# A change to a kernel

A Trainium2 kernel in Tile for eight cores. Each change is traced through the code before it is run; then its result is given, and at the end why.

## The inputs

From the reference program:

~~~python
kernel_name = 'mk_adaln_d1_jaxref_r8_829cce'
~~~

The reference program's inputs, by name, type and shape, before any split over the cores:

~~~text
L0_attn_x: bfloat16 [2, 512, 256]
L0_attn_Wq: bfloat16 [256, 256]
L0_attn_bq: bfloat16 [256]
L0_attn_Wk: bfloat16 [64, 256]
L0_attn_bk: bfloat16 [64]
L0_attn_Wv: bfloat16 [64, 256]
L0_attn_bv: bfloat16 [64]
L0_attn_Wo: bfloat16 [256, 256]
L0_attn_bo: bfloat16 [256]
L0_ffn_w_gate: bfloat16 [256, 8]
L0_ffn_w1: bfloat16 [8, 256, 1024]
L0_ffn_w2: bfloat16 [8, 1024, 256]
L0_c: bfloat16 [2, 256]
L0_wmod: bfloat16 [256, 1536]
~~~

## The kernel

This version passes the check below.

~~~python
import numpy as np
import ml_dtypes
from concourse import bass, mybir
BF = mybir.dt.bfloat16
F16 = mybir.dt.float16
F32 = mybir.dt.float32
U32 = mybir.dt.uint32
ALU = mybir.AluOpType
ACT = mybir.ActivationFunctionType
AX = mybir.AxisListType
ENG = mybir.EngineType
GROUPS = [list(range(8))]
ALL = ("core_a", "core_b", "hbm")
UNITS = [[0], [1], [2, 3], [4, 5], [6], [7]]
def input_shard_spec():
    return {
        "L0_attn_x": ("core_a", None, None),
        "L0_c": ("core_a", None),
        "L0_ffn_w1": (ALL, None, None),
        "L0_ffn_w2": (ALL, None, None),
    }
def _tables():
    inv = 1.0 / 10000.0 ** (np.arange(0, 8, 2, dtype=np.float64) / 8)
    ang = np.arange(512, dtype=np.float64)[:, None] * inv[None, :]
    c8 = np.concatenate([np.cos(ang), np.cos(ang)], -1)
    s8 = np.concatenate([-np.sin(ang), np.sin(ang)], -1)
    cs = np.concatenate([c8, s8], -1) * 8.0 ** -0.25
    kt = np.zeros((128, 65), np.float32)
    kt[:, 0:64] = cs.reshape(4, 128, 16).transpose(1, 0, 2).reshape(128, 64)
    kt[1, 64] = kt[4, 64] = -1.0
    own = np.zeros((8, 128, 28), np.float32)
    for r in range(8):
        own[r, :, 0:16] = cs[128 * (r % 4):128 * (r % 4) + 128]
        own[r, :, 16 + r] = 1.0
        own[r, :, 24 + r % 4] = 1.0
    p = np.arange(128)
    ident = np.eye(128)
    upper = (p[:, None] < p[None, :]).astype(np.float32)
    iota1 = np.broadcast_to(np.arange(1, 129), (128, 128))
    return own.reshape(1024, 28), kt, ident.astype(ml_dtypes.bfloat16), np.concatenate([upper, iota1], 1).astype(ml_dtypes.bfloat16)
def kernel(tc, ins, outs):
    nc = tc.nc
    out = outs[0]
    V, S, G, T = nc.vector, nc.scalar, nc.gpsimd, nc.tensor
    own_np, kt_np, id_np, cb_np = _tables()
    own_d = nc.inline_tensor(own_np, "own_tab")
    kt_d = nc.inline_tensor(kt_np, "rope_tab")
    id_d = nc.inline_tensor(id_np, "id_tab")
    cb_d = nc.inline_tensor(cb_np, "bf_tab")
    with tc.tile_pool(name="sb", bufs=1) as sb, tc.tile_pool(name="ps", bufs=1, space=bass.MemoryType.PSUM) as pp:
        def t(name, shape, dt=F32):
            return sb.tile(shape, dt, name=name)
        def pA(shape, dt=F32):
            return pp.tile(shape, dt, name="A", tag="A", bufs=3)
        def pB(shape, dt=F32):
            return pp.tile(shape, dt, name="B", tag="B", bufs=3)
        def pC(shape, dt=F32):
            return pp.tile(shape, dt, name="C", tag="C", bufs=1)
        def pO(shape, dt=F32):
            return pp.tile(shape, dt, name="O", tag="O", bufs=1)
        xa = t("xa", [128, 4, 256], BF)
        wkv = t("wkv", [128, 256], BF)
        wq = t("wq", [128, 2, 256], BF)
        cT = t("cT", [128, 2], BF)
        wm = t("wm", [128, 2, 1536], BF)
        ident = t("ident", [128, 128], BF)
        cb = t("cb", [128, 256], BF)
        ktab = t("ktab", [128, 65])
        owt = t("owt", [128, 28])
        xo = t("xo", [128, 256], BF)
        brow = t("brow", [1, 384], BF)
        bob = t("bob", [128, 256], BF)
        wo = t("wo", [128, 2, 256], BF)
        wg = t("wg", [128, 2, 8], BF)
        w1 = t("w1", [128, 2, 1024], BF)
        w2 = t("w2", [128, 8, 256], BF)
        x = ins["L0_attn_x"]
        nc.sync.dma_start(out=cT[:], in_=ins["L0_c"][0, :].rearrange("(k p) -> p k", p=128))
        nc.sync.dma_start(out=xa[:], in_=x[0, :, :].rearrange("(t p) f -> p t f", p=128))
        nc.sync.dma_start(out=ident[:], in_=id_d[:, :])
        nc.sync.dma_start(out=wm[:, :, 0:512], in_=ins["L0_wmod"][:, 0:512].rearrange("(k p) f -> p k f", p=128))
        nc.sync.dma_start(out=wq[:], in_=ins["L0_attn_Wq"][:, :].rearrange("(k p) f -> p k f", p=128))
        nc.sync.dma_start(out=brow[:, 0:256], in_=ins["L0_attn_bq"].rearrange("(a f) -> a f", a=1))
        nc.sync.dma_start(out=brow[:, 320:384], in_=ins["L0_attn_bv"].rearrange("(a f) -> a f", a=1))
        nc.sync.dma_start(out=ktab[:], in_=kt_d[:, :])
        nc.sync.dma_start(out=wm[:, :, 512:1536], in_=ins["L0_wmod"][:, 512:1536].rearrange("(k p) f -> p k f", p=128))
        nc.sync.dma_start(out=wo[:], in_=ins["L0_attn_Wo"][:, :].rearrange("(k p) f -> p k f", p=128))
        nc.sync.dma_start(out=wg[:], in_=ins["L0_ffn_w_gate"][:, :].rearrange("(k p) e -> p k e", p=128))
        nc.sync.dma_start(out=bob[:], in_=ins["L0_attn_bo"].rearrange("(a f) -> a f", a=1).to_broadcast([128, 256]))
        nc.sync.dma_start(out=cb[:], in_=cb_d[:, :])
        nc.sync.dma_start(out=w1[:], in_=ins["L0_ffn_w1"][0, :, :].rearrange("(k p) f -> p k f", p=128))
        nc.sync.dma_start(out=w2[:], in_=ins["L0_ffn_w2"][0, :, :].rearrange("(k p) f -> p k f", p=128))
        pidg = G.partition_id()
        upper = cb[:, 0:128]
        iota1 = cb[:, 128:256]
        sel = owt[:, 16:24]
        ones = t("ones", [128, 128], BF)
        kb = t("kb", [128, 4, 8, 32], BF)
        qb = t("qb", [128, 4, 8, 32], BF)
        kz = t("kz", [128, 8, 512], BF)
        qB = t("qB", [128, len(UNITS), 512], BF)
        m6 = t("m6", [128, 2, 2, 128], BF)
        R6 = t("R6", [128, 5, 128], BF)
        va = t("va", [128, 4, 8, 17], F16)
        b6 = t("b6", [1, 128], BF)
        mhalf = t("mhalf", [128, 4])
        tiny = t("tiny", [128, 2])
        en = t("en", [128, 2])
        sil = t("sil", [128, 2])
        shl = t("shl", [128, 2, 2], BF)
        st = t("st", [128, 4, 6])
        mv = t("mv", [128, 4, 2])
        ve = t("ve", [128, 4])
        sm = t("sm", [128, 5, 3])
        st4 = t("st4", [128, 4, 3])
        tab = t("tab", [128, 4, 16])
        tabo = t("tabo", [128, 16])
        xT = t("xT", [128, 2, 512], BF)
        xTo = t("xTo", [128, 2, 128], BF)
        mc = t("mc", [128, 2, 2])
        wT = t("wT", [128, 2, 384], BF)
        whl = t("whl", [128, 2, 2, 384], BF)
        w6h = t("w6h", [128, 384], BF)
        w6 = t("w6", [128, 384], BF)
        R6T = t("R6T", [128, 640], BF)
        k1 = t("k1", [128, 4, 8, 8])
        k2 = t("k2", [128, 4, 8, 8])
        q1 = t("q1", [128, 4, 8, 8])
        q2 = t("q2", [128, 4, 8, 8])
        qf = t("qf", [128, 256])
        v32 = t("v32", [128, 4, 64])
        qA = t("qA", [128, 2, 512], BF)
        mr = t("mr", [128, 1024])
        mr4 = mr[:].rearrange("p (a f) -> p a f", a=4)
        def mod_cols(ps, j, col):
            n = 0
            for k in range(2):
                for h in range(2):
                    T.matmul(ps[:, j:j + 1], wm[:, k, col:col + 128], shl[:, k, h:h + 1], start=(n == 0), stop=(n == 3))
                    n += 1
        gab = t("gab", [128, 2, 256])
        sgn = t("sgn", [128, 2, 256])
        r0 = t("r0", [128, 256])
        cb1 = t("cb1", [128, 256], BF)
        sbr = t("sbr", [128, 256], BF)
        woT = t("woT", [128, 2, 256], BF)
        w32 = t("w32", [128, 2, 256])
        wof = t("wof", [128, 2, 2, 256], BF)
        sc = t("sc", [128, 4])
        sbh = t("sbh", [128, 2, 2], BF)
        wgm = t("wgm", [128, 2, 8])
        wgh = t("wgh", [128, 2, 2, 8], BF)
        gcs = t("gcs", [128, 2, 8])
        wpt = pA([128, 512])
        def warm(n, c=4):
            for i in range(n):
                T.matmul(wpt[:, 0:c * 128].rearrange("p (a f) -> p a f", a=c), ones[:], ones[:].unsqueeze(1).to_broadcast([128, c, 128]), start=True, stop=True)
        def clip(a, src):
            G.tensor_scalar(sgn[:, a, :], mr4[:, src, :], 0.0, 0.5, ALU.is_ge, ALU.subtract)
            G.tensor_mul(gab[:, a, :], mr4[:, src, :], sgn[:, a, :])
            G.tensor_scalar(gab[:, a, :], gab[:, a, :], 0.125, 4.0, ALU.max, ALU.mult)
            G.tensor_mul(gab[:, a, :], gab[:, a, :], sgn[:, a, :])
        def mod_rest():
            clip(0, 0)
            for k in range(2):
                G.tensor_mul(w32[:, k, :], woT[:, k, :], gab[:, 0, :])
            G.tensor_copy(wof[:, 0, :, :], w32[:])
            G.tensor_sub(wof[:, 1, :, :], w32[:], wof[:, 0, :, :])
            G.tensor_mul(r0[:], gab[:, 0, :], bob[:])
            G.tensor_add(r0[:], r0[:], xo[:])
            G.tensor_scalar(cb1[:], mr4[:, 2, :], 1.0, None, ALU.add)
            G.tensor_copy(sbr[:], mr4[:, 1, :])
            clip(1, 3)
        with tc.manual_schedule(engines={ENG.PE, ENG.DVE, ENG.Activation, ENG.Pool}):
            V.memset(ones[:], 1.0)
            V.memset(tiny[:], 0.0)
            V.memset(m6[:].bitcast(F32), 0.0)
            V.memset(R6[:].bitcast(F32), 0.0)
            V.memset(b6[:], 0.0)
            V.memset(kb[:].bitcast(F32), 0.0)
            V.memset(b6[:, 0:3], 1.0)
            V.memset(qb[:].bitcast(F32), 0.0)
            G.dma_start(out=xo[:], in_=x[0, bass.ds((pidg % 4) * 128, 128), :])
            G.dma_start(out=owt[:], in_=own_d[bass.ds(pidg * 128, 128), :])
            G.memset(mhalf[:], -0.5)
            G.memset(kz[:, 0:4, :].bitcast(F32), 0.0)
            G.memset(kb[:, :, :, 24:25], 1.0)
            G.memset(va[:, :, :, 8:9], 1.0)
            S.activation(tiny[:], tiny[:], ACT.Exp)
            S.activation(en[:], cT[:], ACT.Exp, scale=-1.0)
            nc.scalar.dma_start(out=wkv[0:64, :], in_=ins["L0_attn_Wk"][:, :])
            nc.scalar.dma_start(out=wkv[64:128, :], in_=ins["L0_attn_Wv"][:, :])
            nc.scalar.dma_start(out=brow[:, 256:320], in_=ins["L0_attn_bk"].rearrange("(a f) -> a f", a=1))
            V.tensor_scalar(en[:], en[:], 1.0, None, ALU.add)
            V.reciprocal(en[:], en[:])
            V.tensor_mul(sil[:], cT[:], en[:])
            V.tensor_copy(shl[:, :, 0], sil[:])
            V.tensor_sub(shl[:, :, 1], sil[:], shl[:, :, 0])
            warm(6)
            warm(1, 2)
            xps = pB([128, 2, 4, 128], BF)
            for i in range(4):
                for k in range(2):
                    T.transpose(xps[:, k, i, :], xa[:, i, k * 128:(k + 1) * 128], ident[:])
            S.copy(xT[:], xps[:].rearrange("p k i q -> p k (i q)"))
            warm(1, 2)
            mps = pC([128, 4])
            for j in range(4):
                mod_cols(mps, j, j * 128)
            for i in range(4):
                V.bn_stats(st[:, i, :], xa[:, i, :])
            for i in range(4):
                V.bn_aggr(mv[:, i, :], st[:, i, :])
            V.tensor_scalar(ve[:], mv[:, :, 1], 1e-5, None, ALU.add)
            V.tensor_scalar(sm[:, 0:4, 1], mv[:, :, 0], -1.0, None, ALU.mult)
            V.tensor_copy(mc[:, 0, :], mps[:, 0:2])
            V.tensor_scalar(mc[:, 1, :], mps[:, 2:4], 1.0, None, ALU.add)
            mc6 = mc[:].rearrange("p a k -> p k a").unsqueeze(3).to_broadcast([128, 2, 2, 3])
            def m6v(h):
                return m6[:, h, :, 0:6].rearrange("p k (a r) -> p k a r", a=2)
            V.tensor_copy(m6v(0), mc6)
            V.tensor_sub(m6v(1), mc6, m6v(0))
            wps = pB([128, 2, 384], BF)
            for k in range(2):
                for q in range(2):
                    T.transpose(wps[:, k, q * 128:(q + 1) * 128], wq[:, q, k * 128:(k + 1) * 128], ident[:])
                T.transpose(wps[:, k, 256:384], wkv[:, k * 128:(k + 1) * 128], ident[:])
            ops = pO([128, 2, 128], BF)
            for k in range(2):
                T.transpose(ops[:, k, :], xo[:, k * 128:(k + 1) * 128], ident[:])
            for k in range(2):
                S.copy(wT[:, k, :], wps[:, k, :])
            S.copy(xTo[:], ops[:])
            warm(1, 2)
            w6p = pA([128, 384])
            for k in range(2):
                for h in range(2):
                    T.matmul(w6p[:], m6[:, h, k, :], wT[:, k, :], start=(h == 0 and k == 0), stop=False)
            T.matmul(w6p[:], b6[:], brow[:], start=False, stop=True)
            def whl_hi(cs):
                for k in range(2):
                    V.tensor_scalar(whl[:, 0, k, cs], wT[:, k, cs], mc[:, 1, k:k + 1], None, ALU.mult)
            def whl_lo(cs):
                for k in range(2):
                    V.scalar_tensor_tensor(whl[:, 1, k, cs], wT[:, k, cs], mc[:, 1, k:k + 1], whl[:, 0, k, cs], ALU.mult, ALU.subtract)
            ckv, cq = slice(256, 384), slice(0, 256)
            whl_hi(ckv)
            whl_lo(ckv)
            whl_hi(cq)
            G.tensor_tensor(sm[:, 0:4, 2], ve[:], mhalf[:], ALU.pow)
            G.tensor_tensor(sm[:, 0:4, 0], ve[:], sm[:, 0:4, 2], ALU.mult)
            R6v = R6[:, :, 0:6].rearrange("p t (a r) -> p t a r", a=2)
            for sl in (slice(0, 4), slice(4, 5)):
                if sl.start == 4:
                    G.tensor_tensor(st4[:], sm[:, 0:4, :], owt[:, 24:28].unsqueeze(2).to_broadcast([128, 4, 3]), ALU.mult)
                    G.tensor_tensor(st4[:, 0:2, :], st4[:, 0:2, :], st4[:, 2:4, :], ALU.add)
                    G.tensor_tensor(tab[:], ktab[:, 0:64].rearrange("p (t f) -> p t f", t=4), sm[:, 0:4, 2:3].to_broadcast([128, 4, 16]), ALU.mult)
                    G.tensor_tensor(sm[:, 4, :], st4[:, 0, :], st4[:, 1, :], ALU.add)
                G.tensor_copy(R6v[:, sl, :, 0:2], sm[:, sl, 0:2].unsqueeze(3).to_broadcast([128, sl.stop - sl.start, 2, 2]))
                G.tensor_sub(R6v[:, sl, :, 2], sm[:, sl, 0:2], R6v[:, sl, :, 0])
            G.tensor_tensor(tabo[:], owt[:, 0:16], sm[:, 4, 2:3].to_broadcast([128, 16]), ALU.mult)
            G.memset(kz[:, 4:8, :].bitcast(F32), 0.0)
            S.copy(w6h[:], w6p[:])
            V.scalar_tensor_tensor(w6[:], w6h[:], ktab[:, 64:65], w6p[:], ALU.mult, ALU.add)
            whl_lo(cq)
            rps = pC([128, 4, 128], BF)
            for i in range(4):
                T.transpose(rps[:, i, :], R6[:, i, :], ident[:])
            S.copy(R6T[:, 0:512], rps[:].rearrange("p t q -> p (t q)"))
            kvp = pB([128, 4, 128])
            qp = pB([128, 256])
            for h in range(2):
                for k in range(2):
                    for i in range(4):
                        T.matmul(kvp[:, i, :], xT[:, k, i * 128:(i + 1) * 128], whl[:, h, k, 256:384], start=(i == 0 and k == 0 and h == 0), stop=False, skip_group_check=True)
            for k in range(2):
                T.matmul(qp[:], xTo[:, k, :], whl[:, 0, k, 0:256], start=(k == 0), stop=False)
            for i in range(4):
                T.matmul(kvp[:, i, :], R6T[:, i * 128:(i + 1) * 128], w6[:, 256:384], start=False, stop=(i == 3), skip_group_check=True)
            rpo = pO([128, 128], BF)
            T.transpose(rpo[:], R6[:, 4, :], ident[:])
            S.copy(R6T[:, 512:640], rpo[:])
            for k in range(2):
                T.matmul(qp[:], xTo[:, k, :], whl[:, 1, k, 0:256], start=False, stop=False)
            T.matmul(qp[:], R6T[:, 512:640], w6[:, 0:256], start=False, stop=True)
            S.copy(qf[:], qp[:])
            wps2 = pC([128, 2, 256], BF)
            for k in range(2):
                for q in range(2):
                    T.transpose(wps2[:, k, q * 128:(q + 1) * 128], wo[:, q, k * 128:(k + 1) * 128], ident[:])
            S.copy(woT[:], wps2[:])
            rp = [pA([128, 512]), pA([128, 512])]
            def mod_rows(c):
                n = 0
                for k in range(2):
                    for h in range(2):
                        T.matmul(rp[c][:], shl[:, k, h:h + 1].to_broadcast([128, 128]), wm[:, k, 512 + c * 512:1024 + c * 512], start=(n == 0), stop=(n == 3))
                        n += 1
            mod_rows(0)
            cps = pC([128, 4])
            for j in range(4):
                mod_cols(cps, j, 768 + j * 128)
            kk = kvp[:, :, 0:64].rearrange("p t (g d) -> p t g d", g=8)
            qv = qp[:].rearrange("p (g i d) -> p i g d", g=8, i=4)
            qfv = qf[:].rearrange("p (g i d) -> p i g d", g=8, i=4)
            def ktb(a, b):
                return tab[:, :, a:b].unsqueeze(2).to_broadcast([128, 4, 8, b - a])
            def qtb(a, b):
                return tabo[:, a:b].unsqueeze(1).unsqueeze(1).to_broadcast([128, 4, 8, b - a])
            G.tensor_tensor(q2[:, :, :, 0:4], qfv[:, :, :, 4:8], qtb(8, 12), ALU.mult)
            G.tensor_tensor(q2[:, :, :, 4:8], qfv[:, :, :, 0:4], qtb(12, 16), ALU.mult)
            V.tensor_tensor(k1[:], kk, ktb(0, 8), ALU.mult)
            V.tensor_tensor(k2[:, :, :, 0:4], kk[:, :, :, 4:8], ktb(8, 12), ALU.mult)
            V.tensor_tensor(k2[:, :, :, 4:8], kk[:, :, :, 0:4], ktb(12, 16), ALU.mult)
            V.tensor_add(k1[:], k1[:], k2[:])
            V.tensor_copy(kb[:, :, :, 0:8], k1[:])
            S.copy(kb[:, :, :, 16:24], k1[:])
            V.tensor_tensor(q1[:], qv, qtb(0, 8), ALU.mult)
            V.tensor_sub(kb[:, :, :, 8:16], k1[:], kb[:, :, :, 0:8])
            h0, h1 = slice(0, 4), slice(4, 8)
            V.tensor_add(q1[:, :, h0, :], q1[:, :, h0, :], q2[:, :, h0, :])
            V.tensor_copy(qb[:, :, h0, 0:8], q1[:, :, h0, :])
            G.tensor_copy(qb[:, :, h0, 8:16], q1[:, :, h0, :])
            V.tensor_sub(qb[:, :, h0, 16:24], q1[:, :, h0, :], qb[:, :, h0, 0:8])
            G.tensor_add(q1[:, :, h1, :], q1[:, :, h1, :], q2[:, :, h1, :])
            G.tensor_copy(qb[:, :, h1, 0:8], q1[:, :, h1, :])
            G.tensor_copy(qb[:, :, h1, 8:16], q1[:, :, h1, :])
            G.tensor_sub(qb[:, :, h1, 16:24], q1[:, :, h1, :], qb[:, :, h1, 0:8])
            def k_transpose(gh):
                for i in range(4):
                    T.transpose(kps[gh][:, i, :], kb[:, i, gh * 4:gh * 4 + 4, :].rearrange("p g f -> p (g f)"), ident[:])
            def k_copy(g):
                j = g % 4
                S.copy(kz[32 * j:32 * j + 32, g, :], kps[g // 4][32 * j:32 * j + 32, :, :].rearrange("p i q -> p (i q)"))
            qps = {}
            def q_transpose(gh):
                qps[gh] = pB([128, 4, 128], BF)
                for i in range(4):
                    T.transpose(qps[gh][:, i, :], qb[:, i, gh * 4:gh * 4 + 4, :].rearrange("p g f -> p (g f)"), ident[:])
            S.copy(sc[:], cps[:])
            S.copy(mr[:, 0:512], rp[0][:])
            kps = [pC([128, 4, 128], BF), pO([128, 4, 128], BF)]
            k_transpose(0)
            mod_rows(1)
            q_transpose(0)
            k_transpose(1)
            k_copy(0)
            for i in range(4):
                S.activation(v32[:, i, :], kvp[:, i, 64:128], ACT.Copy, scale=sm[:, i, 2:3])
            S.copy(mr[:, 512:1024], rp[1][:])
            for g in (1, 2, 3):
                k_copy(g)
            for u in range(2):
                G.memset(qB[:, u, :].bitcast(F32), 0.0)
            G.tensor_copy(sbh[:, 0, :], sc[:, 0:2])
            G.tensor_scalar(sc[:, 2:4], sc[:, 2:4], 1.0, None, ALU.add)
            G.tensor_sub(sbh[:, 1, :], sc[:, 0:2], sbh[:, 0, :])
            G.tensor_tensor(wgm[:], wg[:], sc[:, 2:4].unsqueeze(2).to_broadcast([128, 2, 8]), ALU.mult)
            G.tensor_copy(wgh[:, 0, :, :], wgm[:])
            G.tensor_sub(wgh[:, 1, :, :], wgm[:], wgh[:, 0, :, :])
            V.tensor_copy(qA[:, 0, :], qps[0][:].rearrange("p i q -> p (i q)"))
            vv = v32[:].rearrange("p t (g d) -> p t g d", g=8)
            G.tensor_copy(va[:, :, :, 0:8], vv)
            G.tensor_sub(va[:, :, :, 9:17], vv, va[:, :, :, 0:8])
            G.memset(qB[:, 2:, :].bitcast(F32), 0.0)
            mod_rest()
        mx = t("mx", [128, 8, 4])
        at = t("at", [128, 8, 4, 8])
        NU = len(UNITS)
        atiles = [(u, g, i) for u, U in enumerate(UNITS) for g in U for i in range(4)]
        btiles = [(u, g, kt) for u, U in enumerate(UNITS) for g in U for kt in range(4)]
        ahl = t("ahl", [128, 2, 256], BF)
        atf = at[:].rearrange("p g i d -> p (g i d)")
        aT = t("aT", [128, 2, 2, 128], BF)
        tiles = {}
        def e_A(n):
            u, g, i = atiles[n]
            tiles["A", n] = ap = pA([128, 512])
            T.matmul(ap[:], qA[:, g // 4, i * 128:(i + 1) * 128], kz[:, g, :], start=True, stop=True)
        def e_R(n):
            u, g, i = atiles[n]
            V.tensor_reduce(mx[:, g, i:i + 1], tiles["A", n][:], AX.X, ALU.max)
        def e_N(u):
            g0, m = UNITS[u][0], len(UNITS[u])
            V.tensor_scalar(qb[:, :, g0:g0 + m, 24], mx[:, g0:g0 + m, :].rearrange("p g i -> p i g"), -1.0, None, ALU.mult)
        def e_T(u):
            g0, m = UNITS[u][0], len(UNITS[u])
            lo = 32 * (g0 % 4)
            tiles["T", u] = tp = pC([128, 4, 128], BF)
            for i in range(4):
                T.transpose(tp[lo:lo + 32 * m, i, :], qb[:, i, g0:g0 + m, :].rearrange("p g f -> p (g f)"), ident[:])
        def e_C(u):
            lo, hi = 32 * (UNITS[u][0] % 4), 32 * (UNITS[u][-1] % 4) + 32
            S.copy(qB[lo:hi, u, :], tiles["T", u][lo:hi, :, :].rearrange("p i q -> p (i q)"))
        def e_B(n):
            u, g, kt = btiles[n]
            tiles["B", n] = bp = pB([128, 512])
            T.matmul(bp[:], kz[:, g, kt * 128:(kt + 1) * 128], qB[:, u, :], start=True, stop=True)
        def e_E(n):
            u, g, kt = btiles[n]
            if kt == 0:
                tiles["P", g] = sb.tile([128, 4, 4, 128], F16, name="P", tag="P", bufs=3)
            S.activation(tiles["P", g][:, kt, :, :].rearrange("p i q -> p (i q)"), tiles["B", n][:], ACT.Exp)
        def e_P(n):
            u, g, kt = btiles[n]
            if g < 7:
                tiles["O", g] = pO([128, 4, 17])
                for i in range(4):
                    for kt in range(4):
                        T.matmul(tiles["O", g][:, i, :], tiles["P", g][:, kt, i, :], va[:, kt, g, :], start=(kt == 0), stop=(kt == 3))
                return
            if kt == 0:
                tiles["O", g] = pO([128, 4, 17])
            for i in range(4):
                T.matmul(tiles["O", g][:, i, :], tiles["P", g][:, kt, i, :], va[:, kt, g, :], start=(kt == 0 and i == 0), stop=(kt == 3 and i == 3), skip_group_check=True)
        def e_O(g):
            tiles["S", g] = sb.tile([128, 4, 17], F32, name="oS", tag="oS", bufs=8)
            S.copy(tiles["S", g][:], tiles["O", g][:])
        def e_Z(g):
            rc = sb.tile([128, 4], F32, name="rc", tag="rc", bufs=3)
            ol = sb.tile([128, 4, 8], F32, name="ol", tag="ol", bufs=3)
            if g < 7:
                oS = tiles["S", g]
                G.tensor_tensor(ol[:], oS[:, :, 0:8], oS[:, :, 9:17], ALU.add)
                V.reciprocal(rc[:], oS[:, :, 8])
                G.tensor_tensor(at[:, g, :, :], ol[:], rc[:].unsqueeze(2).to_broadcast([128, 4, 8]), ALU.mult)
            else:
                op = tiles["O", g]
                V.tensor_copy(ol[:], op[:, :, 9:17])
                V.reciprocal(rc[:], op[:, :, 8])
                V.tensor_tensor(ol[:], op[:, :, 0:8], ol[:], ALU.add)
                rcb = rc[:].unsqueeze(2).to_broadcast([128, 4, 8])
                V.tensor_tensor(at[:, g, :, :], ol[:], rcb, ALU.mult)
                V.tensor_tensor(ahl[:, 0, 224:256].rearrange("p (i d) -> p i d", i=4), ol[:], rcb, ALU.mult)
                V.tensor_sub(ahl[:, 1, 224:256], atf[:, 224:256], ahl[:, 0, 224:256])
            if g == 3 or g == 6:
                cs = slice(0, 128) if g == 3 else slice(128, 224)
                G.tensor_copy(ahl[:, 0, cs], atf[:, cs])
                G.tensor_sub(ahl[:, 1, cs], atf[:, cs], ahl[:, 0, cs])
        def e_q(_):
            q_transpose(1)
        def e_q2(_):
            V.tensor_copy(qA[:, 1, :], qps[1][:].rearrange("p i q -> p (i q)"))
        def e_K(g):
            k_copy(g)
        def e_G(_):
            tiles["G"] = gps = pC([128, 2, 8])
            n = 0
            for h in range(2):
                for k in range(2):
                    T.matmul(gps[:, 0, :], ones[:], wgh[:, h, k, :], start=(n == 0), stop=(n == 3))
                    n += 1
            n = 0
            for h in range(2):
                for k in range(2):
                    T.matmul(gps[:, 1, :], sbh[:, h, k:k + 1].to_broadcast([128, 128]), wg[:, k, :], start=(n == 0), stop=(n == 3))
                    n += 1
        def e_G2(_):
            S.copy(gcs[:], tiles["G"][:])
        def a_transpose(k):
            tiles["a", k] = tps = pC([128, 2, 128], BF)
            for h in range(2):
                T.transpose(tps[:, h, :], ahl[:, h, k * 128:(k + 1) * 128], ident[:])
        def e_a2(_):
            S.copy(aT[:, :, 0, :], tiles["a", 0][:])
        def out_proj(k):
            for h, hw in ((0, 0), (0, 1), (1, 0)):
                T.matmul(tiles["y"][:], aT[:, h, k, :], wof[:, hw, k, :], start=(k == 0 and h == 0 and hw == 0), stop=(k == 1 and h == 1))
        def e_Y(_):
            tiles["y"] = pA([128, 256])
            out_proj(0)
        tk = {}
        def task(name, eng, dur, deps, prio, fn, arg=0, take=None, free=()):
            tk[name] = [eng, dur, deps, prio, fn, arg, take, free]
        for n, (u, g, i) in enumerate(atiles):
            task(("A", n), "PE", 0.265, [("K", g)] + (["q2"] if g >= 4 else []), 1, e_A, n, take="A")
            task(("R", n), "DVE", 0.6, [("A", n)], 2, e_R, n, free=("A",))
            if n:
                tk[("A", n)][2].append(("A", n - 1))
        for u, U in enumerate(UNITS):
            last = max(n for n, a_ in enumerate(atiles) if a_[0] == u)
            task(("N", u), "DVE", 0.07, [("R", last)], 0, e_N, u)
            task(("T", u), "PE", 0.27, [("N", u)], 0, e_T, u, take="C")
            task(("C", u), "ACT", 0.45, [("T", u)], 0, e_C, u, free=("C",))
        for n, (u, g, kt) in enumerate(btiles):
            task(("B", n), "PE", 0.265, [("C", u)] + ([("B", n - 1)] if n else []), 2, e_B, n, take="B")
            task(("E", n), "ACT", 0.478, [("B", n)] + ([("E", n - 1)] if n else []), 2, e_E, n, take="P" if kt == 0 else None, free=("B",))
            if g < 7:
                if kt == 3:
                    task(("P", n), "PE", 0.44, [("E", n)], 3, e_P, n, take="O", free=("P",))
            else:
                task(("P", n), "PE", 0.115, [("E", n), "a2", ("C", NU - 1)] + ([("P", n - 1)] if kt else []), 3, e_P, n, take="O" if kt == 0 else None, free=("P",) if kt == 3 else ())
            if kt == 3:
                if g < 7:
                    task(("O", g), "ACT", 0.11, [("P", n)], 1, e_O, g, free=("O",))
                    task(("Z", g), "DVE", 0.1, [("O", g)], 3, e_Z, g)
                else:
                    task(("Z", g), "DVE", 0.45, [("P", n)], 3, e_Z, g)
        for g in range(8):
            task(("K", g), "ACT", 0.0 if g < 4 else 0.478, [], 1, e_K if g >= 4 else (lambda _: None), g, free=("O",) if g == 7 else ())
        task("q", "PE", 0.27, [("A", 3)], 1, e_q, take="B")
        task("q2", "DVE", 0.34, ["q", ("R", 5)], 1, e_q2, free=("B",))
        task("G", "PE", 0.22, ["q"], 1, e_G, take="C")
        task("G2", "ACT", 0.1, ["G"], 1, e_G2, free=("C",))
        task("a", "PE", 0.14, [("Z", 5), "G2"], 0, a_transpose, 0, take="C")
        task("a2", "ACT", 0.25, ["a"], 1, e_a2, free=("C",))
        task("y", "PE", 0.27, ["a2", ("R", 31)], 4, e_Y, take="A")
        free = {"PE": 0.0, "DVE": 0.4, "ACT": 2.0}
        slots = {"A": [0.0, 0.0, 0.0], "B": [0.0, 0.0, 0.0], "C": [0.0], "O": [], "P": [0.0, 0.0, 0.0]}
        fin_t, order, left = {}, [], dict(tk)
        while left:
            best = None
            for name, (eng, dur, deps, prio, fn, arg, take, fr) in left.items():
                if any(d not in fin_t for d in deps) or (take and not slots[take]):
                    continue
                lat = [fin_t[d] + (0.06 if tk[d][0] == eng else 0.2 if tk[d][0] == "PE" else 0.16) for d in deps]
                r = max([free[eng]] + lat + ([min(slots[take]) + 0.16] if take else []))
                key = (r if r > free[eng] + 0.13 else free[eng], prio, r)
                if best is None or key < best[0]:
                    best = (key, name, r)
            _, name, r = best
            eng, dur, deps, prio, fn, arg, take, fr = left.pop(name)
            if take:
                slots[take].remove(min(slots[take]))
            fin_t[name] = free[eng] = r + dur
            for f in fr:
                slots[f].append(r + dur)
            order.append((r, len(order), fn, arg))
        with tc.manual_schedule(engines={ENG.PE, ENG.DVE, ENG.Activation}):
            for _, _, fn, arg in order:
                fn(arg)
        a_transpose(1)
        V.tensor_copy(aT[:, :, 1, :], tiles["a", 1][:])
        out_proj(1)
        yp = tiles["y"]
        x1 = t("x1", [128, 256])
        V.tensor_tensor(x1[:], yp[:], r0[:], ALU.add)
        st2 = t("st2", [128, 6])
        mv2 = t("mv2", [128, 2])
        rs2 = t("rs2", [128, 1])
        V.bn_stats(st2[:], x1[:])
        V.bn_aggr(mv2[:], st2[:])
        V.tensor_scalar(rs2[:], mv2[:, 1:2], 1e-5, None, ALU.add)
        G.tensor_tensor(rs2[:], rs2[:], mhalf[:, 0:1], ALU.pow)
        xhl = t("xhl", [128, 2, 256], BF)
        S.copy(xhl[:, 0, :], x1[:])
        V.tensor_sub(xhl[:, 1, :], x1[:], xhl[:, 0, :])
        x1T = t("x1T", [128, 2, 2, 128], BF)
        for h in range(2):
            tps = pB([128, 2, 128], BF)
            for k in range(2):
                T.transpose(tps[:, k, :], xhl[:, h, k * 128:(k + 1) * 128], ident[:])
            (S.copy if h == 0 else V.tensor_copy)(x1T[:, h, :, :], tps[:])
        lp = pO([128, 8])
        n = 0
        for h, hw in ((0, 0), (0, 1), (1, 0)):
            for k in range(2):
                T.matmul(lp[:], x1T[:, h, k, :], wgh[:, hw, k, :], start=(n == 0), stop=(n == 5))
                n += 1
        pay = t("pay", [128, 264], BF)
        y2 = t("y2", [128, 256])
        nmean = t("nmean", [128, 1])
        lg = t("lg", [128, 8])
        m8 = t("m8", [128, 8])
        ix = t("ix", [128, 8], U32)
        ixf = t("ixf", [128, 1])
        with tc.manual_schedule(engines={ENG.DVE}):
            V.tensor_scalar(nmean[:], mv2[:, 0:1], -1.0, None, ALU.mult)
            V.tensor_tensor(y2[:], x1[:], cb1[:], ALU.mult)
            V.scalar_tensor_tensor(y2[:], cb1[:], nmean[:], y2[:], ALU.mult, ALU.add)
            V.scalar_tensor_tensor(lg[:], gcs[:, 0, :], nmean[:], lp[:], ALU.mult, ALU.add)
            V.scalar_tensor_tensor(lg[:], lg[:], rs2[:], gcs[:, 1, :], ALU.mult, ALU.add)
            V.max(m8[:], lg[:])
            V.scalar_tensor_tensor(pay[:, 0:256], y2[:], rs2[:], sbr[:], ALU.mult, ALU.add)
            V.max_index(ix[:], m8[:], lg[:])
            V.tensor_scalar(ixf[:], ix[:, 0:1], 1.0, None, ALU.add)
            V.tensor_scalar(pay[:, 256:264], iota1[:, 0:8], ixf[:], None, ALU.is_equal)
        nm = t("nm", [128, 1])
        gs = t("gs", [128, 1])
        ge = t("ge", [128, 8])
        V.tensor_scalar(nm[:], m8[:, 0:1], -1.0, None, ALU.mult)
        S.activation(ge[:], lg[:], ACT.Exp, bias=nm[:], accum_out=gs[:])
        S.activation(tiny[:], ge[:, 0:2], ACT.Gelu_apprx_tanh)
        V.reciprocal(gs[:], gs[:])
        gg = t("gg", [128, 256])
        V.tensor_scalar(gg[:], gab[:, 1, :], gs[:], None, ALU.mult)
        every = t("every", [128, 8, 264], BF)
        eo = t("eo", [128, 256], BF)
        eoa = t("eoa", [128, 8, 256], BF)
        fin = t("fin", [128, 256], BF)
        fina = t("fina", [128, 8, 256], BF)
        with tc.collective(replica_groups=GROUPS, shared_outs=[every[:], eoa[:], fina[:]], sems=3) as cc:
            s0, s1, s2 = cc.sems
            inc = cc.remote_dma_broadcast_einops(every[:], pay[:], remote_sem=s0, repeat="R p f -> S p R f")
            cc.wait_inc(s0, inc, acquire=[every[:]])
            man = tc.manual_schedule(engines={ENG.PE, ENG.DVE})
            man.__enter__()
            wpt2 = pA([128, 256])
            def warm2(n):
                for i in range(n):
                    T.matmul(wpt2[:], ones[:, 0:128], pay[:, 0:256], start=True, stop=True)
            warm2(16)
            ohs = t("ohs", [128, 8, 8])
            V.tensor_tensor(ohs[:], every[:, :, 256:264], sel.unsqueeze(1).to_broadcast([128, 8, 8]), ALU.mult)
            oh = every[:, :, 256:264]
            pos = pC([128, 8, 8])
            for r in range(7):
                nr = 7 - r
                T.matmul(pos[:, r + 1:8, :], ones[:, 0:128], every[:, r, 256:264].unsqueeze(1).to_broadcast([128, nr, 8]), start=(r == 0), stop=False, skip_group_check=True)
            T.matmul(pos[:], upper, oh, start=False, stop=True, skip_group_check=True)
            t2 = t("t2", [128, 8, 8])
            V.scalar_tensor_tensor(t2[:], pos[:], 1.0, ohs[:], ALU.add, ALU.mult)
            px = t("px", [128, 8])
            V.tensor_reduce(px[:], t2[:], AX.X, ALU.add)
            D = t("D", [128, 8, 128], BF)
            warm2(6)
            for r in range(8):
                V.tensor_scalar(D[:, r, :], iota1, px[:, r:r + 1], None, ALU.is_equal)
            t1 = t("t1", [128, 8, 8])
            V.scalar_tensor_tensor(t1[:], pos[:], 1.0, oh, ALU.add, ALU.mult)
            xdT = t("xdT", [128, 2, 128], BF)
            xd = [pA([128, 128]), pA([128, 128])]
            for r in range(8):
                for k in range(2):
                    T.matmul(xd[k][:], every[:, r, k * 128:(k + 1) * 128], D[:, r, :], start=(r == 0), stop=(r == 7))
            for k in range(2):
                (V.tensor_copy if k == 0 else S.copy)(xdT[:, k, :], xd[k][:])
            t3 = t("t3", [128, 8, 8])
            G.tensor_tensor(t3[:], t1[:].rearrange("p r e -> p e r"), sel.unsqueeze(1).to_broadcast([128, 8, 8]), ALU.mult)
            po8 = t("po8", [128, 8])
            V.tensor_reduce(po8[:], t3[:], AX.X, ALU.add)
            D2 = t("D2", [128, 8, 128], BF)
            for e in range(8):
                V.tensor_scalar(D2[:, e, :], iota1, po8[:, e:e + 1], None, ALU.is_equal)
            hT = t("hT", [128, 8, 128], BF)
            ep = pO([128, 256])
            for c in range(4):
                hp = pB([128, 2, 128])
                for f in range(2):
                    fb = c * 2 + f
                    for k in range(2):
                        T.matmul(hp[:, f, :], w1[:, k, fb * 128:(fb + 1) * 128], xdT[:, k, :], start=(k == 0), stop=(k == 1))
                S.activation(hT[:, c * 2:c * 2 + 2, :], hp[:], ACT.Gelu_apprx_tanh)
            for f in range(8):
                T.matmul(ep[:], hT[:, f, :], w2[:, f, :], start=(f == 0), stop=(f == 7))
            dps = pB([128, 8, 128], BF)
            for e in range(8):
                T.transpose(dps[:, e, :], D2[:, e, :], ident[:])
            V.tensor_copy(eo[:], ep[:])
            CW = t("CW", [128, 8, 128], BF)
            V.tensor_copy(CW[:], dps[:])
            man.__exit__(None, None, None)
            inc = cc.remote_dma_broadcast_einops(eoa[:], eo[:], remote_sem=s1, repeat="R p f -> S p R f")
            cc.wait_inc(s1, inc, acquire=[eoa[:]])
            fp = pO([128, 256])
            for e in range(8):
                T.matmul(fp[:], CW[:, e, :], eoa[:, e, :], start=(e == 0), stop=(e == 7))
            f1 = t("f1", [128, 256])
            V.tensor_tensor(f1[:], fp[:], gg[:], ALU.mult)
            V.tensor_tensor(fin[:], f1[:], x1[:], ALU.add)
            inc = cc.remote_dma_broadcast_einops(fina[:], fin[:], remote_sem=s2, repeat="R p f -> S p R f")
            cc.wait_inc(s2, inc, acquire=[fina[:]])
        nc.sync.dma_start(out=out[:, :, :].rearrange("b (t p) f -> p (b t) f", p=128), in_=fina[:])
~~~

## The check

Each version is built for the chip and then run in the instruction-level simulator with its race detector on. The run must end, and the outputs must be finite and agree with the reference within bounds. A version can fail by a data race, a semaphore race, a deadlock, NaN or inf, wrong values, a read of memory that it has not written, or a refusal by the build. The simulator fills memory that was never written with NaN and refuses most reads of bytes that still belong to an earlier tile. Tile gives a tile its slot at its first write; tiles of one tag take their slots in the order in which the code first writes them, while other ready work may be reordered; a deadlock over slots is found when the kernel is built.

## Change 1, to the kernel above

~~~diff
--- before.py
+++ after.py
@@ -11,7 +11,15 @@
 ENG = mybir.EngineType
 GROUPS = [list(range(8))]
 ALL = ("core_a", "core_b", "hbm")
-UNITS = [[0], [1], [2, 3], [4, 5], [6], [7]]
+UNITS = [[0], [1], [2], [3], [4, 5], [6], [7]]
+C_ON_DVE = 2
+ORDER = (
+    "A0 A1 R0 A2 K1 K0 m R1 K2 K3 R2 A3 K4 A4 R3 A5 K5 q K6 N0 A6 R4 T0 K7 R6 A7 C0 R7 A8 n B0 R8 B1 E0 G R5 A9 E1 A10 B2 R9 g A11 E2 B3 N1 R10 T1 E3 A12 w "
+    "A13 C1 R11 P3 B4 R13 O0 B5 E4 B6 R12 A14 E5 B7 R14 A15 E6 A16 N2 E7 R15 A17 T2 R17 P7 C2 A18 N3 R16 O1 A19 B8 R18 T3 E8 B9 A20 R19 C3 B10 B11 E9 R20 "
+    "A21 A22 E10 R21 B12 E11 A23 B13 R22 E12 B14 R23 P11 E13 A24 E14 A25 N4 R24 T4 O2 A26 C4 B15 R25 A27 E15 B16 Z2 R27 B17 E16 B18 R26 A28 E17 A29 B19 E18 "
+    "N5 R29 A30 B20 E19 B21 R30 E20 A31 B22 R28 E21 T5 B23 E22 C5 P19 R31 E23 B24 B25 O4 E24 N6 B26 Z4 Z0 T6 Z1 E25 P23 C6 E26 B27 B28 O5 E27 B29 Z5 P15 "
+    "E28 B30 O3 E29 B31 Z3 a E30 P27 b O6 E31 y Z6 P28 P29 P30 P31 Z7 "
+)
 def input_shard_spec():
     return {
         "L0_attn_x": ("core_a", None, None),
@@ -168,13 +176,11 @@
             G.tensor_sub(wof[:, 1, :, :], w32[:], wof[:, 0, :, :])
             G.tensor_mul(r0[:], gab[:, 0, :], bob[:])
             G.tensor_add(r0[:], r0[:], xo[:])
-            G.tensor_scalar(cb1[:], mr4[:, 2, :], 1.0, None, ALU.add)
             G.tensor_copy(sbr[:], mr4[:, 1, :])
-            clip(1, 3)
         with tc.manual_schedule(engines={ENG.PE, ENG.DVE, ENG.Activation, ENG.Pool}):
             V.memset(ones[:], 1.0)
+            V.memset(m6[:].bitcast(F32), 0.0)
             V.memset(tiny[:], 0.0)
-            V.memset(m6[:].bitcast(F32), 0.0)
             V.memset(R6[:].bitcast(F32), 0.0)
             V.memset(b6[:], 0.0)
             V.memset(kb[:].bitcast(F32), 0.0)
@@ -187,8 +193,8 @@
             G.memset(kb[:, :, :, 24:25], 1.0)
             G.memset(va[:, :, :, 8:9], 1.0)
             S.activation(tiny[:], tiny[:], ACT.Exp)
+            nc.scalar.dma_start(out=wkv[0:64, :], in_=ins["L0_attn_Wk"][:, :])
             S.activation(en[:], cT[:], ACT.Exp, scale=-1.0)
-            nc.scalar.dma_start(out=wkv[0:64, :], in_=ins["L0_attn_Wk"][:, :])
             nc.scalar.dma_start(out=wkv[64:128, :], in_=ins["L0_attn_Wv"][:, :])
             nc.scalar.dma_start(out=brow[:, 256:320], in_=ins["L0_attn_bk"].rearrange("(a f) -> a f", a=1))
             V.tensor_scalar(en[:], en[:], 1.0, None, ALU.add)
@@ -240,13 +246,14 @@
             def whl_hi(cs):
                 for k in range(2):
                     V.tensor_scalar(whl[:, 0, k, cs], wT[:, k, cs], mc[:, 1, k:k + 1], None, ALU.mult)
-            def whl_lo(cs):
-                for k in range(2):
+            def whl_lo(cs, ks=(0, 1)):
+                for k in ks:
                     V.scalar_tensor_tensor(whl[:, 1, k, cs], wT[:, k, cs], mc[:, 1, k:k + 1], whl[:, 0, k, cs], ALU.mult, ALU.subtract)
             ckv, cq = slice(256, 384), slice(0, 256)
             whl_hi(ckv)
             whl_lo(ckv)
             whl_hi(cq)
+            whl_lo(cq, (0,))
             G.tensor_tensor(sm[:, 0:4, 2], ve[:], mhalf[:], ALU.pow)
             G.tensor_tensor(sm[:, 0:4, 0], ve[:], sm[:, 0:4, 2], ALU.mult)
             R6v = R6[:, :, 0:6].rearrange("p t (a r) -> p t a r", a=2)
@@ -262,7 +269,7 @@
             G.memset(kz[:, 4:8, :].bitcast(F32), 0.0)
             S.copy(w6h[:], w6p[:])
             V.scalar_tensor_tensor(w6[:], w6h[:], ktab[:, 64:65], w6p[:], ALU.mult, ALU.add)
-            whl_lo(cq)
+            whl_lo(cq, (1,))
             rps = pC([128, 4, 128], BF)
             for i in range(4):
                 T.transpose(rps[:, i, :], R6[:, i, :], ident[:])
@@ -273,14 +280,14 @@
                 for k in range(2):
                     for i in range(4):
                         T.matmul(kvp[:, i, :], xT[:, k, i * 128:(i + 1) * 128], whl[:, h, k, 256:384], start=(i == 0 and k == 0 and h == 0), stop=False, skip_group_check=True)
-            for k in range(2):
-                T.matmul(qp[:], xTo[:, k, :], whl[:, 0, k, 0:256], start=(k == 0), stop=False)
             for i in range(4):
                 T.matmul(kvp[:, i, :], R6T[:, i * 128:(i + 1) * 128], w6[:, 256:384], start=False, stop=(i == 3), skip_group_check=True)
             rpo = pO([128, 128], BF)
             T.transpose(rpo[:], R6[:, 4, :], ident[:])
             S.copy(R6T[:, 512:640], rpo[:])
             for k in range(2):
+                T.matmul(qp[:], xTo[:, k, :], whl[:, 0, k, 0:256], start=(k == 0), stop=False)
+            for k in range(2):
                 T.matmul(qp[:], xTo[:, k, :], whl[:, 1, k, 0:256], start=False, stop=False)
             T.matmul(qp[:], R6T[:, 512:640], w6[:, 0:256], start=False, stop=True)
             S.copy(qf[:], qp[:])
@@ -289,7 +296,7 @@
                 for q in range(2):
                     T.transpose(wps2[:, k, q * 128:(q + 1) * 128], wo[:, q, k * 128:(k + 1) * 128], ident[:])
             S.copy(woT[:], wps2[:])
-            rp = [pA([128, 512]), pA([128, 512])]
+            rp = [pA([128, 512])]
             def mod_rows(c):
                 n = 0
                 for k in range(2):
@@ -341,15 +348,11 @@
             S.copy(mr[:, 0:512], rp[0][:])
             kps = [pC([128, 4, 128], BF), pO([128, 4, 128], BF)]
             k_transpose(0)
-            mod_rows(1)
             q_transpose(0)
             k_transpose(1)
             k_copy(0)
             for i in range(4):
                 S.activation(v32[:, i, :], kvp[:, i, 64:128], ACT.Copy, scale=sm[:, i, 2:3])
-            S.copy(mr[:, 512:1024], rp[1][:])
-            for g in (1, 2, 3):
-                k_copy(g)
             for u in range(2):
                 G.memset(qB[:, u, :].bitcast(F32), 0.0)
             G.tensor_copy(sbh[:, 0, :], sc[:, 0:2])
@@ -391,7 +394,7 @@
                 T.transpose(tp[lo:lo + 32 * m, i, :], qb[:, i, g0:g0 + m, :].rearrange("p g f -> p (g f)"), ident[:])
         def e_C(u):
             lo, hi = 32 * (UNITS[u][0] % 4), 32 * (UNITS[u][-1] % 4) + 32
-            S.copy(qB[lo:hi, u, :], tiles["T", u][lo:hi, :, :].rearrange("p i q -> p (i q)"))
+            (V.tensor_copy if u >= NU - C_ON_DVE else S.copy)(qB[lo:hi, u, :], tiles["T", u][lo:hi, :, :].rearrange("p i q -> p (i q)"))
         def e_B(n):
             u, g, kt = btiles[n]
             tiles["B", n] = bp = pB([128, 512])
@@ -437,12 +440,18 @@
                 cs = slice(0, 128) if g == 3 else slice(128, 224)
                 G.tensor_copy(ahl[:, 0, cs], atf[:, cs])
                 G.tensor_sub(ahl[:, 1, cs], atf[:, cs], ahl[:, 0, cs])
-        def e_q(_):
-            q_transpose(1)
         def e_q2(_):
             V.tensor_copy(qA[:, 1, :], qps[1][:].rearrange("p i q -> p (i q)"))
         def e_K(g):
-            k_copy(g)
+            if g:
+                k_copy(g)
+        def e_m(_):
+            rp.append(pB([128, 512]))
+            mod_rows(1)
+        def e_m2(_):
+            S.copy(mr[:, 512:1024], rp[1][:])
+            G.tensor_scalar(cb1[:], mr4[:, 2, :], 1.0, None, ALU.add)
+            clip(1, 3)
         def e_G(_):
             tiles["G"] = gps = pC([128, 2, 8])
             n = 0
@@ -469,66 +478,10 @@
         def e_Y(_):
             tiles["y"] = pA([128, 256])
             out_proj(0)
-        tk = {}
-        def task(name, eng, dur, deps, prio, fn, arg=0, take=None, free=()):
-            tk[name] = [eng, dur, deps, prio, fn, arg, take, free]
-        for n, (u, g, i) in enumerate(atiles):
-            task(("A", n), "PE", 0.265, [("K", g)] + (["q2"] if g >= 4 else []), 1, e_A, n, take="A")
-            task(("R", n), "DVE", 0.6, [("A", n)], 2, e_R, n, free=("A",))
-            if n:
-                tk[("A", n)][2].append(("A", n - 1))
-        for u, U in enumerate(UNITS):
-            last = max(n for n, a_ in enumerate(atiles) if a_[0] == u)
-            task(("N", u), "DVE", 0.07, [("R", last)], 0, e_N, u)
-            task(("T", u), "PE", 0.27, [("N", u)], 0, e_T, u, take="C")
-            task(("C", u), "ACT", 0.45, [("T", u)], 0, e_C, u, free=("C",))
-        for n, (u, g, kt) in enumerate(btiles):
-            task(("B", n), "PE", 0.265, [("C", u)] + ([("B", n - 1)] if n else []), 2, e_B, n, take="B")
-            task(("E", n), "ACT", 0.478, [("B", n)] + ([("E", n - 1)] if n else []), 2, e_E, n, take="P" if kt == 0 else None, free=("B",))
-            if g < 7:
-                if kt == 3:
-                    task(("P", n), "PE", 0.44, [("E", n)], 3, e_P, n, take="O", free=("P",))
-            else:
-                task(("P", n), "PE", 0.115, [("E", n), "a2", ("C", NU - 1)] + ([("P", n - 1)] if kt else []), 3, e_P, n, take="O" if kt == 0 else None, free=("P",) if kt == 3 else ())
-            if kt == 3:
-                if g < 7:
-                    task(("O", g), "ACT", 0.11, [("P", n)], 1, e_O, g, free=("O",))
-                    task(("Z", g), "DVE", 0.1, [("O", g)], 3, e_Z, g)
-                else:
-                    task(("Z", g), "DVE", 0.45, [("P", n)], 3, e_Z, g)
-        for g in range(8):
-            task(("K", g), "ACT", 0.0 if g < 4 else 0.478, [], 1, e_K if g >= 4 else (lambda _: None), g, free=("O",) if g == 7 else ())
-        task("q", "PE", 0.27, [("A", 3)], 1, e_q, take="B")
-        task("q2", "DVE", 0.34, ["q", ("R", 5)], 1, e_q2, free=("B",))
-        task("G", "PE", 0.22, ["q"], 1, e_G, take="C")
-        task("G2", "ACT", 0.1, ["G"], 1, e_G2, free=("C",))
-        task("a", "PE", 0.14, [("Z", 5), "G2"], 0, a_transpose, 0, take="C")
-        task("a2", "ACT", 0.25, ["a"], 1, e_a2, free=("C",))
-        task("y", "PE", 0.27, ["a2", ("R", 31)], 4, e_Y, take="A")
-        free = {"PE": 0.0, "DVE": 0.4, "ACT": 2.0}
-        slots = {"A": [0.0, 0.0, 0.0], "B": [0.0, 0.0, 0.0], "C": [0.0], "O": [], "P": [0.0, 0.0, 0.0]}
-        fin_t, order, left = {}, [], dict(tk)
-        while left:
-            best = None
-            for name, (eng, dur, deps, prio, fn, arg, take, fr) in left.items():
-                if any(d not in fin_t for d in deps) or (take and not slots[take]):
-                    continue
-                lat = [fin_t[d] + (0.06 if tk[d][0] == eng else 0.2 if tk[d][0] == "PE" else 0.16) for d in deps]
-                r = max([free[eng]] + lat + ([min(slots[take]) + 0.16] if take else []))
-                key = (r if r > free[eng] + 0.13 else free[eng], prio, r)
-                if best is None or key < best[0]:
-                    best = (key, name, r)
-            _, name, r = best
-            eng, dur, deps, prio, fn, arg, take, fr = left.pop(name)
-            if take:
-                slots[take].remove(min(slots[take]))
-            fin_t[name] = free[eng] = r + dur
-            for f in fr:
-                slots[f].append(r + dur)
-            order.append((r, len(order), fn, arg))
+        emit = {"A": e_A, "R": e_R, "N": e_N, "T": e_T, "C": e_C, "B": e_B, "E": e_E, "P": e_P, "O": e_O, "Z": e_Z, "K": e_K, "q": lambda _: q_transpose(1), "w": e_q2, "m": e_m, "n": e_m2, "G": e_G, "g": e_G2, "a": lambda _: a_transpose(0), "b": e_a2, "y": e_Y}
         with tc.manual_schedule(engines={ENG.PE, ENG.DVE, ENG.Activation}):
-            for _, _, fn, arg in order:
-                fn(arg)
+            for task in ORDER.split():
+                emit[task[0]](int(task[1:] or 0))
         a_transpose(1)
         V.tensor_copy(aT[:, :, 1, :], tiles["a", 1][:])
         out_proj(1)
~~~

### Trace

1. The diff in order.
- `UNITS` becomes seven units and `ORDER` a literal order. `qB` becomes `[128, 7, 512]` BF, 1 KiB more per partition.
- `mod_rest` loses `cb1` and `clip(1, 3)`.
- The `m6` memset moves ahead of `tiny`, and one `wkv` DMA moves ahead of the `en` Exp.
- `whl_lo` is split by `k`.
- The two high-part `qp` matmuls move after the `rpo` transpose.
- `rp` holds one A tile. `mod_rows(1)` and `k_copy(1..3)` leave the prologue.
- `e_C` goes to VectorE for u >= 5.
- `e_m` takes a B tile for `rp[1]`; `e_m2` copies it and runs `cb1` and `clip(1, 3)`.
- The task simulator is replaced by `emit`.

2. Prologue moves. `whl_lo(cq, (0,))` reads `whl[:, 0, 0, 0:256]`, written just before by `whl_hi(cq)`; the k=1 half stays before its matmuls. The `qp` group now runs start at k=0, then k=1, the two low parts, and the `R6T` stop, with one `start`. `kvp` lies in another bank, so no flag is cleared across groups. First writes of tag B still run xps, wps, kvp, qp. Both `wkv` halves are still loaded. All of this keeps the same arithmetic.

3. Moved reads. `mod_rows(1)` writes `rp[1]`; is it defined? `e_m` appends it to a one-element list, so index 1 exists, and it is [128,512] F32, exactly 2 KiB, one bank. `n` follows `m` in `ORDER` and fills `mr[:, 512:1024]`, that is `mr4` rows 2 and 3, which `cb1` and `clip(1, 3)` read afterwards. `mod_rest` still reads only rows 0 and 1, written by `S.copy(mr[:, 0:512], rp[0][:])`. `cb1` and `gab[:, 1, :]` are first used after the attention block. No unwritten read here.

4. `emit` parsing: `int(task[1:] or 0)` gives 0 for bare letters. K0 does nothing, and `k_copy(0)` is still in the prologue. Coverage: A, R, B, E 0..31; N, T, C 0..6; P3, 7, 11, 15, 19, 23, 27, 28..31; O0..6; Z0..7; K0..7. Nothing is missing.

5. Units. Tiles 0-3 are g0, 4-7 g1, 8-11 g2, 12-15 g3, 16-23 unit 4, 24-27 unit 5, 28-31 unit 6.
- Does each N follow its reductions? N0 follows R3. N1 follows R5, the last of R4..R7 emitted. N2 follows R11, N3 follows R15, N4 follows R23, N5 follows R26 (R27 came earlier), and N6 follows R31.
- B0, B4, B8, B12, B16, B24, B28 each follow C0..C6.
- A4, A8, A12 follow K1, K2, K3; A16 follows `w`; A24 and A28 follow K6 and K7.
Each read therefore has its writer earlier in program order, and Tile adds the wait.

6. Unit geometry. u=2 uses partitions 64:96 and u=3 uses 96:128; for unit 4, `lo`=0 and 64 partitions. `qB` outside those rows is zeroed by the Pool memsets over u=0, 1 and `2:`, which now covers five units. `kz[:, g]` is zero off its own quadrant, so the extra quadrant of unit 4 multiplies by zero. The VectorE copy for u=5, 6 reads bf16 PSUM and writes SBUF bf16; the Trainium skill's PSUM page permits VectorE reads of any dtype there.

7. Tag C, one slot. Chain: kps[0] read by K0..K3, T0, C0, G, g, T1, C1, T2, C2, T3, C3, T4, C4, T5, C5, T6, C6, a, b. No taker precedes the previous reader. On VectorE, R28, C5, R31, N6, Z4, Z0, Z1, C6 needs T5 then T6; T6 needs C5 and N6, both earlier.

8. Tag O, one slot. kps[1] ends at K7, before P3. Then P3 O0, P7 O1, P11 O2, P19 O4, P23 O5, P15 O3, P27 O6, P28..P31 Z7. Strictly alternating.

9. Tag B, three slots. At `m`, kvp, qp and qps[0] were last read in earlier code. Then rp[1] and qps[1] are live; `n` frees rp[1] before B0. With qps[1] held until `w`, B0 and B1 make three; E0 precedes B2, E1 precedes B2, E2 precedes B3. Middle: after E8, B9, B10, B11 are live, then E9 and E10 precede B12. End: B27 and B28 are live after E26, E27 precedes B29, and E28 precedes B30. Never above three.

10. Tag A, three slots. A0, A1, R0, A2, R1, R2, A3. Later A4, A5, A6 are live until R4. R6 comes before R5: live tiles are 5, then 5 and 7, then 5 and 8, then R8, R5. A11, A12, A13 are three before R11. Last: A28, A31, then R28, R31, and `y`. Never above three, but the out-of-order reads raise a question: if slots rotated strictly, A8 would want A5's slot, freed by R5, while R8 is ahead of R5 on VectorE. That would be a cycle. The slot is instead given at first write from whichever slots are free, and when A8 is written two of the three are free or held by completed work, so no cycle arises.

11. Tag P, three slots, same question. P15 is put off past P23. E12 uses the slot freed by P3, E16 that of P7, E20 that of P11. At E24, g3, g4 and g5 were live, and P19 has released g4; so E24 has a slot without P15. Under rotation it would wait for P15, while B27 ahead of P15 waits for E24's B slot; free-slot allocation removes that edge. E28 follows P23 and P15.

12. Z order: Z2, Z4, Z0, Z1, Z5, Z3, Z6, Z7. `g == 3` copies columns 0:128, needing groups 0..3, all emitted. `g == 6` copies 128:224, needing 4, 5, 6, all emitted. `a` follows Z3. Each Z reads `tiles["S", g]` after its O. `oS` has 8 slots for 7 tiles. The fourth `rc` (Z1) waits for Z2's GpSimd multiply, which depends on O2 and earlier Pool work, not on later VectorE work. That closes it.

13. The tail. `b` needs `a`; `a` needs O3, which is ahead of `b` on ScalarE. `y` needs `b` and `wof`; P28 needs O6. PE order `a P27 y P28` meets no reverse wait. P28..P31 start flags only at kt=0, i=0, with one group in the bank.

14. Weighing. Arithmetic is unchanged apart from splitting a unit into two. The riskiest new access is E24's first write of the P tile with P15 still to come; `P19` standing earlier in `ORDER` closes it under free-slot allocation. The remaining doubt is a slot deadlock, should allocation be stricter. The forecast is a pass.

Verdict before the run: it passes the check (chance of passing: 83 in 100).

### Result

The version passed the check.

## Why change 1 passed

A near version read memory that it had not written, or went out of bounds:

~~~text
concourse.bass_interp.WorkerFailure: Worker process crashed during simulation: 1 (exit code 1), 2 (exit code 1), 3 (exit code 1), 4 (exit code 1), 5 (exit code 1), 6 (exit code 1), 7 (exit code 1), 8 (exit code 1)
Worker 1 raised RuntimeError: Attempt to read data for sbuf tensor mr_169 (id: 58) accessed memory that's uninitialized
(The other workers' errors are in this exception's `raised`, and on stderr.)
~~~

From that version to this one:

~~~diff
--- before.py
+++ after.py
@@ -12,12 +12,12 @@
 GROUPS = [list(range(8))]
 ALL = ("core_a", "core_b", "hbm")
-UNITS = [[0], [1], [2, 3], [4, 5], [6], [7]]
+UNITS = [[0], [1], [2], [3], [4, 5], [6], [7]]
 C_ON_DVE = 2
 ORDER = (
-    "A0 A1 R0 A2 K1 K0 m R2 K2 K3 R1 A3 n q R3 A4 A5 R4 A6 K4 N0 R5 A7 K5 T0 K6 R7 A8 C0 w A9 K7 N1 R8 B0 T1 E0 R9 B1 A10 E1 B2 R6 B3 C1 A11 R10 E2 A12 G "
-    "R11 E3 A13 B4 g R12 A14 E4 B5 R14 A15 E5 B6 R15 B7 E6 A16 P3 N2 E7 R13 T2 O0 A17 R16 C2 A18 P7 R18 B8 O1 A19 R17 E8 A20 B9 R20 B10 E9 B11 A21 R19 E10 "
-    "A22 B12 R21 E11 A23 B13 E12 R23 A24 E13 B14 B15 N3 Z1 E14 R24 T3 A25 C3 P11 R25 E15 A26 B16 O2 R26 A27 E16 B17 B18 R27 E17 A28 B19 E18 R28 A29 B20 E19 "
-    "B21 R29 A30 E20 B22 N4 R30 E21 T4 A31 E22 C4 B23 P15 R31 E23 B24 O3 B25 N5 E24 Z3 T5 R22 B26 E25 P23 C5 E26 B27 Z2 B28 O5 E27 B29 Z5 P19 E28 B30 O4 Z0 "
-    "E29 B31 Z4 a E30 P27 b O6 E31 y Z6 P28 P29 P30 P31 Z7 "
+    "A0 A1 R0 A2 K1 K0 m R1 K2 K3 R2 A3 K4 A4 R3 A5 K5 q K6 N0 A6 R4 T0 K7 R6 A7 C0 R7 A8 n B0 R8 B1 E0 G R5 A9 E1 A10 B2 R9 g A11 E2 B3 N1 R10 T1 E3 A12 w "
+    "A13 C1 R11 P3 B4 R13 O0 B5 E4 B6 R12 A14 E5 B7 R14 A15 E6 A16 N2 E7 R15 A17 T2 R17 P7 C2 A18 N3 R16 O1 A19 B8 R18 T3 E8 B9 A20 R19 C3 B10 B11 E9 R20 "
+    "A21 A22 E10 R21 B12 E11 A23 B13 R22 E12 B14 R23 P11 E13 A24 E14 A25 N4 R24 T4 O2 A26 C4 B15 R25 A27 E15 B16 Z2 R27 B17 E16 B18 R26 A28 E17 A29 B19 E18 "
+    "N5 R29 A30 B20 E19 B21 R30 E20 A31 B22 R28 E21 T5 B23 E22 C5 P19 R31 E23 B24 B25 O4 E24 N6 B26 Z4 Z0 T6 Z1 E25 P23 C6 E26 B27 B28 O5 E27 B29 Z5 P15 "
+    "E28 B30 O3 E29 B31 Z3 a E30 P27 b O6 E31 y Z6 P28 P29 P30 P31 Z7 "
 )
 def input_shard_spec():
@@ -177,7 +177,5 @@
             G.tensor_mul(r0[:], gab[:, 0, :], bob[:])
             G.tensor_add(r0[:], r0[:], xo[:])
-            G.tensor_scalar(cb1[:], mr4[:, 2, :], 1.0, None, ALU.add)
             G.tensor_copy(sbr[:], mr4[:, 1, :])
-            clip(1, 3)
         with tc.manual_schedule(engines={ENG.PE, ENG.DVE, ENG.Activation, ENG.Pool}):
             V.memset(ones[:], 1.0)
@@ -453,4 +451,6 @@
         def e_m2(_):
             S.copy(mr[:, 512:1024], rp[1][:])
+            G.tensor_scalar(cb1[:], mr4[:, 2, :], 1.0, None, ALU.add)
+            clip(1, 3)
         def e_G(_):
             tiles["G"] = gps = pC([128, 2, 8])
~~~

The easiest place to break was `mr`. The change takes `mod_rows(1)` and `S.copy(mr[:, 512:1024], rp[1][:])` out of the prologue, and `ORDER` issues them later as `m` and `n`. Columns 512:1024 are rows 2 and 3 of `mr4`. Their readers, `G.tensor_scalar(cb1[:], mr4[:, 2, :], ...)` and `clip(1, 3)`, move with them: `e_m2` issues the copy first and those reads directly after it, so Tile records a write before the read and adds the wait. Of the reads of `mr4`, `mod_rest()` keeps only those in `clip(0, 0)` and `sbr`, of rows 0 and 1, filled by `S.copy(mr[:, 0:512], rp[0][:])`.

The near version left the two readers in `mod_rest()`, which runs before any `ORDER` task. In program order nothing had yet written rows 2 and 3, so no dependency existed to wait on. Its message, uninitialized data in `mr_169`, fits that. The message gives no instruction; likely the `cb1` read, which comes first of the two. In the kernel before the change, the copy in the prologue preceded `mod_rest()` and protected the same lines.

The deciding rule comes from the code and message: Tile orders a read only behind a write already issued, and the simulator refuses most reads of unwritten bytes, here that of `mr`.

On a chip. No chip run of this version is shown, and a pass in the simulator leaves that open.

The trace in hindsight. Step 3 decided it: "`n` follows `m` in `ORDER` and fills `mr[:, 512:1024]`, that is `mr4` rows 2 and 3, which `cb1` and `clip(1, 3)` read afterwards."

One wording there is loose, though true of the changed kernel: "`mod_rest` still reads only rows 0 and 1". Before the change it read rows 0 to 3; only the removal of `cb1` and `clip(1, 3)` brings it to 0 and 1.

Step 12's "Each Z reads `tiles["S", g]` after its O" is false for Z7: there is no O7, and `e_Z(7)` reads `tiles["O", 7]` directly, after P31 in `ORDER`; this does no harm. The recounts of tags A, B, C, O and P against `ORDER` hold. Steps 10 and 11 lean on slots coming from a free pool, as the description of Tile's scheduler has it; the pass settles their open doubt about a slot deadlock at build for this order. A strictly rotating allocation was not run.

To carry over. When a change moves the write of part of a buffer to a later place in program order, find every read of exactly those columns, helper functions included, and check that each is issued after the moved write.
